# A change to a kernel

A Trainium2 kernel in raw Bass. Each change is traced through the code before it is run; then its result is given, and at the end why.

## The inputs

From the reference program:

~~~python
kernel_name = 'mk_seq_postln_d1_jaxref_r4_d1c03f'
~~~

The reference program's inputs, by name, type and shape:

~~~text
L0_attn_hidden_state: float32 [2, 1024, 512]
L0_attn_Wq: float32 [512, 512]
L0_attn_bq: float32 [512]
L0_attn_Wk: float32 [512, 128]
L0_attn_bk: float32 [128]
L0_attn_Wv: float32 [512, 128]
L0_attn_bv: float32 [128]
L0_attn_Wo: float32 [512, 512]
L0_attn_bo: float32 [512]
L0_ffn_gate_w: float32 [32, 512]
L0_ffn_w_gate_up: float32 [32, 512, 704]
L0_ffn_w_down: float32 [32, 352, 512]
L0_ffn_ws_gate_up: float32 [512, 1408]
L0_ffn_ws_down: float32 [704, 512]
~~~

## The kernel

This version passes the check below. Parts that the changes do not touch are left out, as marked.

~~~python
from contextlib import ExitStack
import concourse.bass as bass
from concourse import mybir
F32 = mybir.dt.float32
BF16 = mybir.dt.bfloat16
I32 = mybir.dt.int32
U32 = mybir.dt.uint32
ALU = mybir.AluOpType
ACT = mybir.ActivationFunctionType
AX = mybir.AxisListType
P = 128
NB, SEQ, H = 2, 1024, 512
T = NB * SEQ
HC = H // P
NH, NG, HD = 32, 8, 16
REP = NH // NG
KV = NG * HD
UNITS = NB * NG
QT = SEQ // P
BLK = 512
NBLK = T // BLK
BT = BLK // P
# ... lines 23 to 30 left out
E, K, G, TG = 32, 6, 8, 3
C = 96
SCALE = 16.0
I = 352
FT = [(0, 128), (128, 128), (256, 96)]
SI = 704
SFT = [(n * P, min(P, SI - n * P)) for n in range((SI + P - 1) // P)]
# ... lines 38 to 43 stand in the diff
def build(nc, x, Wq, bq, Wk, bk, Wv, bv, Wo, bo, gate_w, w_gate_up, w_down, ws_gate_up, ws_down, out):
    xf = x.rearrange("b s h -> (b s) h")
    of = out.rearrange("b s h -> (b s) h")
    q_parts = nc.dram_tensor("q_parts", (3, H, T), BF16).ap()
    k_parts = nc.dram_tensor("k_parts", (3, KV, T), BF16).ap()
    o_raw = nc.dram_tensor("o_raw", (UNITS, P, SEQ), F32).ap()
    inv_den = nc.dram_tensor("inv_den", (NB * NH, SEQ), F32).ap()
    x1_rows = nc.dram_tensor("x1_rows", (T, H), F32).ap()
    x1T_blocks = nc.dram_tensor("x1T_blocks", (NBLK, P, HC * BLK), F32).ap()
    total = nc.dram_tensor("total", (T + C, H), F32).ap()
    with ExitStack() as ctx:
        def sb(name, shape, dt, where=ctx):
            return where.enter_context(nc.sbuf_tensor(name, shape, dt))
        def sem(name):
            return ctx.enter_context(nc.semaphore(name))
        pair = [ctx.enter_context(nc.psum_tensor(f"pair{n}", [P, 1024], F32)) for n in range(4)]
        def bank(n):
            return pair[n // 2][:, (n % 2) * 512:(n % 2) * 512 + 512]
        ident = sb("ident", [P, P], F32)
        Wo_sb = sb("Wo_sb", [P, HC, H], F32)
        bo_bc = sb("bo_bc", [P, H], F32)
        gw_rows = sb("gw_rows", [E, H], F32)
        gwT = sb("gwT", [P, HC, E], F32)
        wsgu = sb("wsgu", [P, HC, 2 * SI], F32)
        wsd = sb("wsd", [P, NSF, H], F32)
        eps_col = sb("eps_col", [P, 1], F32)
# ... lines 70 to 114 left out
        before = sb("before", [P, P], BF16, st2)
# ... lines 116 to 130 left out
        pre1 = [sb(f"pre1_{k}", [P, H], F32, st3) for k in range(2)]
# ... lines 132 to 134 left out
        x1_out = [sb(f"x1_out{k}", [P, BT, H], F32, st3) for k in range(2)]
        x1T = [sb(f"x1T{k}", [P, HC, BLK], F32, st3) for k in range(2)]
        sb("room3", [P, ROOM3], F32, st3)
        num = [sb(f"num{k}", [P, HC, BLK], F32, st3) for k in range(2)]
        inv = [sb(f"inv{k}", [P, HC, BLK], F32, st3) for k in range(2)]
        x_res = [sb(f"x_res{k}", [P, BT, H], F32, st3) for k in range(2)]
# ... lines 141 to 143 left out
        wd = [sb(f"wd{k}", [P, len(FT), H], F32, st6) for k in range(2)]
        xg = [sb(f"xg{k}", [C, H], F32, st6) for k in range(GR)]
# ... lines 146 to 148 left out
        e_out = [sb(f"e_out{k}", [C, H], F32, st6) for k in range(2)]
        st4 = ExitStack()
        sx = [sb(f"sx{k}", [P, HC, BLK], F32, st4) for k in range(2)]
        sx_rows = sb("sx_rows", [P, BT, H], F32, st4)
        s_sig = [sb(f"s_sig{k}", [P, BLK], F32, st4) for k in range(2)]
        s_hid = sb("s_hid", [P, NSF, BLK], F32, st4)
        s_sum = [sb(f"s_sum{k}", [P, BT, H], F32, st4) for k in range(2)]
        st4.close()
        st7 = ExitStack()
        wgu += [sb(f"wgu{k}", [P, HC, 2 * I], F32, st7) for k in range(2, GR)]
# ... lines 159 to 169 stand in the diff
        w_loaded = sem("w_loaded")
        w2_loaded = sem("w2_loaded")
        consts_made = sem("consts_made")
        ones_made = sem("ones_made")
        pool_step = sem("pool_step")
        bias_ready = sem("bias_ready")
        x_loaded = [sem(f"x_loaded{k}") for k in range(2)]
        x_turned = sem("x_turned")
        xT_act = sem("xT_act")
        xT_dve = sem("xT_dve")
# ... lines 180 to 182 left out
        v_kept = sem("v_kept")
        part1 = sem("part1")
        full_ready = sem("full_ready")
# ... lines 186 to 189 left out
        gw_loaded = sem("gw_loaded")
        gw_turned = sem("gw_turned")
# ... lines 192 to 195 left out
        s_reduced = sem("s_reduced")
# ... lines 197 to 239 left out
        sx_loaded = [sem(f"sx_loaded{k}") for k in range(2)]
        sx1_loaded = sem("sx1_loaded")
        s_gate = sem("s_gate")
        s_up = sem("s_up")
        s_silu = sem("s_silu")
        s_hidden = sem("s_hidden")
# ... lines 246 to 254 left out
        gathered = [sem(f"gathered{k}") for k in range(GR)]
        xg_turned = sem("xg_turned")
        xgT_ready = sem("xgT_ready")
        e_up = sem("e_up")
        e_silu = sem("e_silu")
        e_hidden = sem("e_hidden")
# ... lines 261 to 273 stand in the diff
        JOBS = HC + 1
        def project_sync(sp):
            sp.dma_start(x_in[0][:], xf[0:BLK, :].rearrange("(t p) h -> p t h", p=P)).then_inc(x_loaded[0], 16)
            for dst, src in ((Wq_sb, Wq), (Wk_sb, Wk), (Wv_sb, Wv)):
                sp.dma_start(dst[:], src.rearrange("(c p) n -> p c n", p=P)).then_inc(w_loaded, 16)
            with nc.allow_non_contiguous_dma(reason="biases as columns"):
# ... lines 280 to 282 left out
            sp.dma_start(x_in[1][:], xf[BLK:2 * BLK, :].rearrange("(t p) h -> p t h", p=P)).then_inc(x_loaded[1], 16)
            sp.dma_start(gw_rows[:], gate_w).then_inc(gw_loaded, 16)
            sp.dma_start(Wo_sb[:], Wo.rearrange("(c p) n -> p c n", p=P)).then_inc(w2_loaded, 16)
            sp.dma_start(bo_bc[:], bo.rearrange("(a n) -> a n", a=1).broadcast_to([P, H])).then_inc(w2_loaded, 16)
            sp.dma_start(wsgu[:], ws_gate_up.rearrange("(c p) n -> p c n", p=P)).then_inc(w2_loaded, 16)
            full = SI // P
            sp.dma_start(wsd[:, 0:full, :],
                         ws_down[0:full * P, :].rearrange("(c p) n -> p c n", p=P)).then_inc(w2_loaded, 16)
            sp.dma_start(wsd[0:SI - full * P, full, :], ws_down[full * P:SI, :]).then_inc(w2_loaded, 16)
            for blk in range(NBLK):
                for j in range(JOBS):
                    m = JOBS * blk + j
                    sp.wait_ge(part3, m + 1)
                    tok = slice(blk * BLK, (blk + 1) * BLK)
                    dst = q_parts[:, j * P:(j + 1) * P, tok] if j < HC else k_parts[:, :, tok]
                    sp.dma_start(dst.rearrange("s p n -> p s n"), qk_split[m % 2][:]).then_inc(parts_stored[m % 2], 16)
                if blk == 2:
                    for k in range(2):
                        sp.wait_ge(parts_stored[k], 16 * (JOBS + 1))
                    load_unit(sp, 0, 0)
                    load_unit(sp, 1, 1)
                if blk + 2 < NBLK:
                    sp.wait_ge(x_turned, HC * (blk + 1))
                    rows = xf[(blk + 2) * BLK:(blk + 3) * BLK, :]
                    sp.dma_start(x_in[blk % 2][:], rows.rearrange("(t p) h -> p t h", p=P)).then_inc(x_loaded[blk % 2], 16)
        def project_pool(pool):
            nc.gpsimd.memset(ident[:], 0.0).then_inc(pool_step, 1)
# ... lines 310 to 313 left out
            nc.gpsimd.memset(eps_col[:], EPS).then_inc(consts_made, 1)
# ... lines 315 to 318 left out
            with pool.Fori(0, NB) as i:
                for m in range(2 * JOBS):
                    pool.wait_ge(rest_ready, 2 * JOBS * i + m + 3)
                    settle(pool)
                    nc.gpsimd.tensor_copy(qk_split[m % 2][:, 1, :], qk_rest[m % 2][:]).then_inc(part2, 1)
        def project_tensor(pe):
            pe.wait_ge(consts_made, 5)
            with pe.Fori(0, NB) as i:
                for k in range(2):
                    blk = 2 * i + k
                    pe.wait_ge(x_loaded[k], 16 * i + 16)
                    for c in range(HC):
                        pe.wait_ge(xT_act if c % 2 == 0 else xT_dve, 2 * blk + c // 2 + 1)
                        for t in range(BT):
                            last = nc.tensor.transpose(bank(c % 2)[:, t * P:(t + 1) * P],
                                                       x_in[k][:, t, c * P:(c + 1) * P], ident[:])
                        last.then_inc(x_turned, 1)
                    pe.wait_ge(w_loaded, 96)
                    pe.wait_ge(xT_act, 2 * blk + 3)
                    pe.wait_ge(xT_dve, 2 * blk + 3)
                    for j in range(JOBS):
                        pe.wait_ge(full_ready, JOBS * blk + j + 1)
                        w = Wq_sb[:, :, j * P:(j + 1) * P] if j < HC else Wk_sb[:]
                        for c in range(HC):
                            last = nc.tensor.matmul(bank(2 + j), w[:, c, :], xT[k][:, c, :], start=(c == 0), stop=(c == HC - 1))
                        last.then_inc(job_done, 1)
                    pe.wait_ge(v_kept, blk + 1)
                    for t in range(BT):
                        for c in range(HC):
                            last = nc.tensor.matmul(bank(7)[:, t * P:(t + 1) * P], xT[k][:, c, t * P:(t + 1) * P],
                                                    Wv_sb[:, c, :], start=(c == 0), stop=(c == HC - 1))
                    last.then_inc(v_done, 1)
        def project_scalar(act):
            act.sem_inc(xT_act, 1)
            act.sem_inc(full_ready, JOBS)
            act.wait_ge(bias_ready, 2)
            with act.Fori(0, NB) as i:
                for k in range(2):
                    blk = 2 * i + k
                    for c in (0, 2):
                        act.wait_ge(x_turned, HC * blk + c + 1)
                        act.wait_ge(v_done, blk + 1)
                        nc.scalar.activation(xT[k][:, c, :], bank(0), ACT.Copy).then_inc(xT_act, 1)
                    for j in range(JOBS):
                        m = JOBS * k + j
                        act.wait_ge(job_done, JOBS * blk + j + 1)
                        act.wait_ge(rest_ready, JOBS * blk + j + 1)
                        nc.scalar.activation(qk_full[m % 2][:], bank(2 + j), ACT.Identity, bias=bias_qk[:, j:j + 1],
                                             scale=HD ** -0.5 if j < HC else 1.0).then_inc(full_ready, 1)
                        act.wait_ge(full_ready, JOBS * blk + j + JOBS + 1)
                        act.wait_ge(parts_stored[m % 2], 16 * JOBS * i + 16 * (m // 2) + 16)
                        nc.scalar.activation(qk_split[m % 2][:, 0, :], qk_full[m % 2][:], ACT.Copy).then_inc(part1, 1)
        def project_vector(dve):
            dve.sem_inc(xT_dve, 1)
            dve.sem_inc(rest_ready, 2)
            nc.vector.memset(V_all[:], 1.0).then_inc(ones_made, 1)
            dve.wait_ge(w_loaded, 96)
            nc.vector.tensor_scalar(bias_qk[:, 0:HC], bias_in[:, 0:HC], HD ** -0.5, None, ALU.mult).then_inc(bias_ready, 1)
            nc.vector.tensor_copy(bias_qk[:, HC:HC + 1], bias_in[:, HC:HC + 1]).then_inc(bias_ready, 1)
            dve.sem_inc(v_kept, 1)
            dve.wait_ge(ones_made, 1)
            with dve.Fori(0, NB) as i:
                for k in range(2):
                    blk = 2 * i + k
                    for c in (1, 3):
                        dve.wait_ge(x_turned, HC * blk + c + 1)
                        dve.wait_ge(v_done, blk + 1)
                        nc.vector.tensor_copy(xT[k][:, c, :], bank(1)).then_inc(xT_dve, 1)
                    for j in range(JOBS):
                        m = JOBS * k + j
                        n = JOBS * blk + j
                        dve.wait_ge(part1, n + 1)
                        dve.wait_ge(full_ready, n + JOBS + 1)
                        nc.vector.tensor_tensor(qk_rest[m % 2][:], qk_full[m % 2][:], qk_split[m % 2][:, 0, :],
                                                ALU.subtract).then_inc(rest_ready, 1)
                        dve.wait_ge(rest_ready, n + 3)
                        dve.wait_ge(part2, n + 1)
                        nc.vector.tensor_tensor(qk_split[m % 2][:, 2, :], qk_rest[m % 2][:], qk_split[m % 2][:, 1, :],
                                                ALU.subtract).then_inc(part3, 1)
                    dve.wait_ge(v_done, blk + 3)
                    dst = V_all[:, bass.ds(i * NG, NG), k * BT:(k + 1) * BT, 0:HD].rearrange("p g t d -> p t g d")
# ... lines 400 to 405 stand in the diff
            return isinstance(e, int) and e in which
        def load_unit(sp, u, buf):
            b, g = u // NG, u % NG
            for s, (kp, qp) in enumerate(TERMS):
                rows = slice(s * HD, (s + 1) * HD)
                for qb in range(2):
                    sp.dma_start(Qa[buf][rows, qb, :, :],
                                 q_parts[qp, bass.ds(g * REP * HD, REP * HD), bass.ds(b * SEQ + qb * BLK, BLK)]
                                 .rearrange("(h d) n -> d h n", h=REP)).then_inc(qk_loaded[buf], 16)
                sp.dma_start(Ka[buf][rows, :], k_parts[kp, bass.ds(g * HD, HD), bass.ds(b * SEQ, SEQ)])\
                  .then_inc(qk_loaded[buf], 16)
        LOADS = 48 * len(TERMS)
        def by_units(eng, emit):
# ... lines 419 to 422 left out
            for u in range(13, UNITS):
                emit(u, u % 3, u // 3)
        def attend_sync(sp):
            for k in range(2):
                sp.wait_ge(parts_stored[k], 16 * (JOBS * NB + 1))
# ... lines 428 to 458 left out
        def attend_pool(pool):
            pool.sem_inc(max_ready, 2)
            pool.wait_ge(v_kept, NBLK + 1)
            def split_max(u, qb):
# ... lines 463 to 465 left out
                step = 3 * (2 * u + qb)
                nc.gpsimd.tensor_copy(max_split[qb][:, 0, :], max_full[qb][:]).then_inc(max_step, 1)
                pool.wait_ge(max_step, step + 1)
                settle(pool)
                nc.gpsimd.tensor_tensor(max_rest[:], max_full[qb][:], max_split[qb][:, 0, :], ALU.subtract).then_inc(max_step, 1)
                pool.wait_ge(max_step, step + 2)
                settle(pool)
                nc.gpsimd.tensor_copy(max_split[qb][:, 1, :], max_rest[:]).then_inc(max_step, 1)
                pool.wait_ge(max_step, step + 3)
                settle(pool)
                nc.gpsimd.tensor_tensor(max_split[qb][:, 2, :], max_rest[:], max_split[qb][:, 1, :],
                                        ALU.subtract).then_inc(max_ready, 1)
            def copy_V(u, k):
                nc.gpsimd.tensor_copy(V_unit[k][:].rearrange("p t d -> p (t d)"),
                                      V_all[:, bass.ds(u, 1), :, :].rearrange("p a t d -> p (a t d)")).then_inc(v_unit_ready, 1)
            for k in range(2):
                pool.sem_inc(max_rows[k], 48)
# ... lines 483 to 503 left out
        def score_half(pe, g, buf, n, half, round_):
            qb = n // NS
            n %= NS
            if half == 0:
                if n == 0 and qb == 0:
                    pe.wait_ge(qk_loaded[buf], LOADS * (round_ + 1))
                pe.wait_ge(s_reduced, NS * g + n + 1)
# ... lines 511 to 517 left out
        def turn_max(pe, g, qb, last=False):
            pe.wait_ge(s_reduced, NS * (g + 1) + (2 if last else 3))
            nc.tensor.transpose(pair[0][0:NS, 0:P], rowmax[qb][:], ident[:]).then_inc(max_turned, 1)
        def stream_half(pe, u, buf, round_, j):
# ... lines 522 to 524 left out
                score_half(pe, 2 * u + 1, buf, NS + NS - rest + i, j % 2, round_)
                return
            n = i - rest
            if j % 2 == 0 and n == 2:
                turn_max(pe, 2 * u + 1, 1)
            if j % 2 == 0 and n == NS + 2:
# ... lines 531 to 548 stand in the diff
                pe.wait_ge(exp_done, REP * (STEPS * u + s + 1))
                if s == 0:
                    pe.wait_ge(v_unit_ready, u + 1)
                if kt == 0 and not (known(u, 0) and s == 0):
                    pe.wait_ge(o_copied, 2 * u + qb)
                for h in range(REP):
                    last = nc.tensor.matmul(bank(7)[32 * h:32 * h + 32, :], V_unit[buf][:, kt, :],
                                            probs[s % 2][:, h, :], start=(kt == 0), stop=(kt == QT - 1),
                                            tile_position=(0, 32 * h))
                last.then_inc(pv_done, 1)
            def emit(u, buf, round_):
                first = known(u, 0)
                final = known(u, UNITS - 1)
                def st(s, h):
# ... lines 563 to 568 left out
                    mm = nc.tensor.matmul(bank(4 + (buf + n) % 3), Ka[buf][0:KM, kt * P:(kt + 1) * P],
# ... lines 570 to 574 left out
                for s in range(STEPS):
# ... lines 576 to 587 left out
                    if final and s == STEPS // 2 + LEAD - STEPS:
                        turn_max(pe, 2 * u + 1, 1, last=True)
            by_units(pe, emit)
            pv(UNITS - 1, STEPS - 1, (UNITS - 1) % 3)
        def attend_vector(dve):
            def maxima(g, qb, first=False):
                dve.wait_ge(max_turned, g + 1)
                for n in range(NS):
                    if n == 1 and not first:
                        keep_max(g - 1, 1 - qb)
                    dve.wait_ge(s_ready, NS * g + n + 1)
                    nc.vector.tensor_reduce(rowmax[qb][:, n:n + 1], pair[n % 2][:], AX.X, ALU.max).then_inc(s_reduced, 1)
            def keep_max(g, qb):
# ... lines 601 to 614 stand in the diff
            for qb in range(2):
                act.sem_inc(o_stored[qb], 16)
            def copy_o(u, qb):
                act.wait_ge(pv_done, STEPS * u + QT * (qb + 1))
                act.wait_ge(o_stored[qb], 16 * u + 16)
                nc.scalar.activation(o_sb[qb][:], bank(7), ACT.Copy).then_inc(o_copied, 1)
            def emit(u, buf, _):
                first = known(u, 0)
                for s in range(STEPS):
                    if not (first and s < 2):
                        act.wait_ge(pv_done, STEPS * u + s - 1)
                    for h in range(REP):
                        n = REP * s + h
                        act.wait_ge(st_ready, REP * STEPS * u + n + 1)
                        nc.scalar.activation(probs[s % 2][:, h, :], bank(4 + (buf + n) % 3), ACT.Exp).then_inc(exp_done, 1)
# ... lines 630 to 634 left out
            copy_o(UNITS - 1, 1)
# ... lines 636 to 645 left out
        def invert_den(dve, b):
            dve.wait_ge(den_loaded, 16 * (b + 1))
            nc.vector.reciprocal(den_c[b][:], den_c[b][:]).then_inc(den_inv, 1)
        def load_mix(sp, b, k):
# ... lines 650 to 652 left out
            for c in range(HC):
                rows = slice(b * NH + 8 * c, b * NH + 8 * c + 8)
                tok = slice(k * BLK, (k + 1) * BLK)
                sp.dma_start(num[k][:, c, :], heads[rows, 0:HD, tok]).then_inc(nd_loaded[k], 16)
# ... lines 657 to 669 left out
        def mix_piece(pool, b, i):
            k, i = i // (HC + BT), i % (HC + BT)
            if i < HC:
                pool.wait_ge(nd_loaded[k], ND * b + ND)
                nc.gpsimd.tensor_tensor(num[k][:, i, :], num[k][:, i, :], inv[k][:, i, :], ALU.mult).then_inc(mix_in, 1)
# ... lines 675 to 681 left out
        def mix_tensor(pe):
            pe.sem_inc(y_done, 2 * BT)
            pe.wait_ge(o_copied, 2 * UNITS)
            pe.wait_ge(gw_ready, 1)
            def project_tile(blk, k, t):
                pe.wait_ge(pre_done, BT * blk + t + 2 * BT - 1)
                for c in range(HC):
                    last = nc.tensor.matmul(bank(t % 2), num[k][:, c, t * P:(t + 1) * P], Wo_sb[:, c, :],
                                            start=(c == 0), stop=(c == HC - 1))
                last.then_inc(y_done, 1)
            def turn_tile(blk, k, t):
                pe.wait_ge(x1_done, BT * blk + t + 1)
                pe.wait_ge(x1T_kept, BT * blk + t + 1)
                for c in range(HC):
                    last = nc.tensor.transpose(bank(2 + t % 2)[:, c * P:(c + 1) * P], x1_out[k][:, t, c * P:(c + 1) * P], ident[:])
                last.then_inc(x1_turned, 1)
            def logit_tile(b, t):
# ... lines 699 to 701 left out
                for c in range(HC):
                    last = nc.tensor.matmul(bank(4)[:, t * E:(t + 1) * E], x1T[t // BT][:, c, t % BT * P:(t % BT + 1) * P],
                                            gwT[:, c, :], start=(c == 0), stop=(c == HC - 1))
                if t == 2 * BT - 1:
                    last.then_inc(logit_done, 1)
# ... lines 707 to 747 left out
        def mix_scalar(act):
# ... lines 749 to 753 left out
            with act.Fori(0, NB) as b:
                for k in range(2):
                    blk = 2 * b + k
                    def std(t):
                        n = BT * blk + t
                        act.wait_ge(mv_done, n + 1)
                        nc.scalar.activation(std1[t % 2][:, 0:1], mv1[t % 2][:, 1:2], ACT.Sqrt, bias=eps_col[:],
                                             scale=1.0).then_inc(std_done, 1)
# ... lines 762 to 779 left out
        def route_pool(pool):
# ... lines 781 to 803 left out
            pool.dma_start(total[T:T + C, :], zero_rows[:]).then_inc(spare_stored, 16)
        def route_vector(dve):
# ... lines 806 to 812 left out
            def choose(dst, values, width, nth, seg):
                for t in range(TT):
                    last = nc.vector.max(out=top8[:, t, :], in_=values[:, t, :])
# ... lines 816 to 873 left out
        def route_tensor(pe):
            pe.wait_ge(sel_ready, 1)
            chosen = sel_bf[:].rearrange("p t e -> p (t e)")
            nc.tensor.matmul(bank(7), all_ones[:], chosen, start=True, stop=True).then_inc(counts_done, 1)
            nc.tensor.matmul(bank(6), before[:], chosen, start=True, stop=True).then_inc(pos_done, 1)
        def shared_sync(sp):
            def load_T(blk):
                sp.wait_ge(s_up, NSF * blk + 1)
                sp.wait_ge(x1T_stored[blk % 2], 16 * (blk // 2) + 32)
                sp.dma_start(sx[blk % 2][:].rearrange("p c n -> p (c n)"), x1T_blocks[blk]).then_inc(sx_loaded[blk % 2], 16)
            def load_rows(blk):
                sp.wait_ge(s_added, BT * blk + BT)
                sp.dma_start(sx_rows[:], x1_rows[blk * BLK:(blk + 1) * BLK, :].rearrange("(t p) h -> p t h", p=P))\
                  .then_inc(sx1_loaded, 16)
            sp.wait_ge(mix_in, HC * NBLK)
            sp.wait_ge(pre_done, BT * (NBLK + 1))
# ... lines 890 to 898 left out
                load_wgu(sp, e, e)
                load_wd(sp, e, e)
            for blk in range(1, NBLK):
                if blk > 1:
                    load_T(blk)
                load_rows(blk)
# ... lines 905 to 924 stand in the diff
                    for f, (f0, fn) in enumerate(SFT):
                        last = nc.tensor.matmul(bank(4 + t % 2), s_hid[0:fn, f, t * P:(t + 1) * P], wsd[0:fn, f, :],
                                                start=(f == 0), stop=(f == NSF - 1))
                    last.then_inc(s_down, 1)
        def table_experts(step):
            n = SLOT_EXPERTS * (step - FIRST_TABLE_STEP)
            return range(n, n + SLOT_EXPERTS) if 0 <= n < E else ()
        TABLES_MADE = FIRST_TABLE_STEP + E // SLOT_EXPERTS
        def slot_table(pe, e):
            pe.wait_ge(hot_ready, e + 1)
            for t in range(TT):
                last = nc.tensor.matmul(bank(6)[0:C, 6 * e:6 * e + 6], onehot[e % 2][:, t, :], facts[:, e, t, :],
                                        start=(t == 0), stop=(t == TT - 1))
            last.then_inc(table_done, 1)
        def onehots(dve, e):
            dve.wait_ge(table_done, e + 1)
            col = slot_of[:, e, :].rearrange("p (t c) -> p t c", c=1)
            nc.vector.tensor_tensor(onehot[e % 2][:], iota_c[:], col.broadcast_to([P, TT, C]), ALU.is_equal)\
              .then_inc(hot_ready, 1)
        def shared_silu(act, blk, f):
            fn = SFT[f][1]
            act.wait_ge(s_gate, NSF * blk + f + 1)
            act.wait_ge(s_hidden, NSF * blk + f + 1)
            nc.scalar.activation(s_sig[f % 2][0:fn, :], bank(f % 2)[0:fn, :], ACT.Silu).then_inc(s_silu, 1)
        def shared_scalar(act):
            for blk in range(NBLK):
                for f in range(NSF):
# ... lines 952 to 954 left out
                act.dma_start(total[blk * BLK:(blk + 1) * BLK, :].rearrange("(t p) h -> p t h", p=P),
                              s_sum[blk % 2][:]).then_inc(s_stored[blk % 2], 16)
        def shared_hidden(dve, blk, f):
            fn = SFT[f][1]
            dve.wait_ge(s_silu, NSF * blk + f + 1)
            dve.wait_ge(s_up, NSF * blk + f + 2 * NSF + 1)
            if f == 0:
                dve.wait_ge(s_down, BT * blk + BT)
            nc.vector.tensor_tensor(s_hid[0:fn, f, :], s_sig[f % 2][0:fn, :], bank(2 + f % 2)[0:fn, :],
                                    ALU.mult).then_inc(s_hidden, 1)
        def shared_vector(dve):
            for blk in range(NBLK):
                k = blk % 2
                for f in range(NSF):
# ... lines 969 to 978 stand in the diff
                    dve.wait_ge(s_down, BT * blk + t + BT + 1)
                    nc.vector.tensor_tensor(s_sum[k][:, t, :], bank(4 + t % 2), sx_rows[:, t, :], ALU.add).then_inc(s_added, 1)
        def slot_rows(dve):
            dve.wait_ge(table_done, E + 2)
            nc.vector.tensor_copy(table[:], bank(6)[0:C, 0:6 * E].rearrange("p (e s) -> p e s", s=6)).then_inc(table_kept, 1)
# ... lines 984 to 991 left out
            link(nc.vector.scalar_tensor_tensor(out=slot_src[:], in0=table[:, :, 1], scalar=float(P), in1=table[:, :, 0],
                                                op0=ALU.mult, op1=ALU.add))
            link(nc.vector.tensor_copy(slot_src_i[:], slot_src[:]))
            link(nc.vector.tensor_scalar(table[:, :, 5], table[:, :, 5], -1.0, 1.0, ALU.mult, ALU.add))
            link(nc.vector.scalar_tensor_tensor(out=slot_src[:], in0=table[:, :, 5], scalar=spare_row[:, 0:1], in1=slot_src[:],
                                                op0=ALU.mult, op1=ALU.add))
            link(nc.vector.tensor_copy(slot_dst_i[:], slot_src[:]))
        SLOT_STEPS = 7
        def load_wgu(sp, e, k):
            src = w_gate_up[e] if isinstance(e, int) else w_gate_up[bass.ds(e, 1), :, :].rearrange("a k n -> (a k) n")
            sp.dma_start(wgu[k][:], src.rearrange("(c p) n -> p c n", p=P)).then_inc(wgu_loaded[k], 16)
        def load_wd(sp, e, k):
            src = w_down[e] if isinstance(e, int) else w_down[bass.ds(e, 1), :, :].rearrange("a k n -> (a k) n")
# ... lines 1005 to 1015 left out
        def experts_sync(sp):
# ... lines 1017 to 1025 left out
            sp.wait_ge(s_up, NSF * (NBLK + 2))
            sp.wait_ge(s_hidden, NSF * NBLK + 2)
# ... lines 1028 to 1075 left out
        def experts_tensor(pe):
            pe.wait_ge(s_added, TT + BT)
            pe.wait_ge(s_hidden, NSF * NBLK + 2)
            pe.wait_ge(table_kept, 1)
            def turn(e, k, r):
# ... lines 1081 to 1083 left out
                for c in range(HC):
                    last = nc.tensor.transpose(bank(0)[:, c * C:(c + 1) * C], xg[k][:, c * P:(c + 1) * P], ident[0:C, 0:C])
                last.then_inc(xg_turned, 1)
            def up(e, k, r):
# ... lines 1088 to 1091 left out
                for b0, off in ((1 + k % 2, 0), (3 + k % 2, I)):
                    for f, (f0, fn) in enumerate(FT):
                        for c in range(HC):
                            last = nc.tensor.matmul(bank(b0)[0:fn, f * C:(f + 1) * C], wgu[k][:, c, off + f0:off + f0 + fn],
                                                    xgT[k % 2][:, c, :], start=(c == 0), stop=(c == HC - 1))
                last.then_inc(e_up, 1)
            def down(e, k, r):
# ... lines 1099 to 1102 left out
                for f, (f0, fn) in enumerate(FT):
                    last = nc.tensor.matmul(bank(5 + k % 2)[0:C, :], e_hid[k % 2][0:fn, f, :], wd[k][0:fn, f, :],
                                            start=(f == 0), stop=(f == len(FT) - 1))
                last.then_inc(e_down, 1)
# ... lines 1107 to 1139 left out
        def experts_vector(dve):
            def hidden(e, k, r):
# ... lines 1142 to 1144 left out
                nc.vector.tensor_tensor(e_hid[k % 2][:, 0:2, :], e_sig[k % 2][:, 0:2, :],
                                        bank(3 + k % 2)[:, 0:2 * C].rearrange("p (f n) -> p f n", f=2),
                                        ALU.mult).then_inc(e_hidden, 1)
                nc.vector.tensor_tensor(e_hid[k % 2][0:FT[2][1], 2, :], e_sig[k % 2][0:FT[2][1], 2, :],
                                        bank(3 + k % 2)[0:FT[2][1], 2 * C:3 * C], ALU.mult).then_inc(e_hidden, 1)
            def scale(e, k, r):
# ... lines 1151 to 1153 left out
                    dve.wait_ge(scattered, 16 * (e - 1))
                nc.vector.tensor_scalar(e_out[k % 2][:], bank(5 + k % 2)[0:C, :], w_col[k][:, 0:1], None,
                                        ALU.mult).then_inc(e_scaled, 1)
            def emit(e, k, r):
                if not known(e, E - 1):
                    hidden(e + 1, (k + 1) % GR, r)
# ... lines 1160 to 1208 stand in the diff
            project_sync(sp)
            attend_sync(sp)
            mix_sync(sp)
            shared_sync(sp)
            experts_sync(sp)
            finish_sync(sp)
# ... lines 1215 to 1222 left out
        def _(pe):
            pe.sem_inc(v_done, 2)
            project_tensor(pe)
            attend_tensor(pe)
            pe.sem_inc(s_up, 2 * NSF)
            pe.sem_inc(s_down, BT)
            pe.sem_inc(table_done, 2)
# ... lines 1230 to 1233 left out
        def _(act):
            for k in range(2):
                act.sem_inc(parts_stored[k], 16)
# ... lines 1237 to 1244 left out
        def _(dve):
            project_vector(dve)
            attend_vector(dve)
            mix_vector(dve)
            dve.sem_inc(s_hidden, 2)
            dve.sem_inc(s_added, BT)
            for k in range(2):
                dve.sem_inc(s_stored[k], 16)
# ... lines 1253 to 1259 stand in the diff
        "L0_ffn_ws_down"]
def kernel(**inputs):
    import numpy as np
    import concourse.bacc as bacc
    from concourse.bass_utils import run_bass_kernel_spmd as run
    nc = bacc.Bacc("TRN2", target_bir_lowering=False, num_devices=1)
# ... lines 1266 to 1270 left out
    args.append(nc.dram_tensor("out_0", (NB, SEQ, H), F32, kind="ExternalOutput").ap())
    build(nc, *args)
    return run(nc, [arrays], core_ids=[0]).results[0]["out_0"]
~~~

## The check

Each version is built for the chip and then run in the instruction-level simulator with its race detector on. The run must end, and the outputs must be finite and agree with the reference within bounds. A version can fail by a data race, a semaphore race, a deadlock, NaN or inf, wrong values, a read of memory that it has not written, or a refusal by the build. The simulator fills memory that was never written with NaN and refuses most reads of bytes that still belong to an earlier tile.

## Change 1, to the kernel above

~~~diff
--- before.py
+++ after.py
@@ -38,6 +38,7 @@
 NSF = len(SFT)
 SLOT_EXPERTS = 2
 FIRST_TABLE_STEP = 4
+FP, FR = 2, 4
 EPS = 1e-5
 ROOM1, ROOM3 = 2048, 256
 GR = 4
@@ -159,11 +160,13 @@
         wd += [sb(f"wd{k}", [P, len(FT), H], F32, st7) for k in range(2, GR)]
         st7.close()
         st5 = ExitStack()
-        f_in = [sb(f"f_in{k}", [P, BT, H], F32, st5) for k in range(2)]
-        f_out = [sb(f"f_out{k}", [P, BT, H], F32, st5) for k in range(2)]
-        stats2 = [sb(f"stats2_{k}", [P, 6], F32, st5) for k in range(2)]
-        mv2 = [sb(f"mv2_{k}", [P, 2], F32, st5) for k in range(2)]
-        std2 = [sb(f"std2_{k}", [P, 2], F32, st5) for k in range(2)]
+        f_in = [sb(f"f_in{k}", [P, FP, H], F32, st5) for k in range(FR)]
+        f_out = [sb(f"f_out{k}", [P, FP, H], F32, st5) for k in range(FR)]
+        stats2 = [sb(f"stats2_{k}", [P, FP, 6], F32, st5) for k in range(2)]
+        mv2 = [sb(f"mv2_{k}", [P, FP, 2], F32, st5) for k in range(2)]
+        std2 = [sb(f"std2_{k}", [P, FP, 1], F32, st5) for k in range(2)]
+        inv2 = [sb(f"inv2_{k}", [P, FP, 1], F32, st5) for k in range(2)]
+        shift2 = [sb(f"shift2_{k}", [P, FP, 1], F32, st5) for k in range(2)]
         st5.close()
         st6.close()
         st2.close()
@@ -261,13 +264,15 @@
         e_down = sem("e_down")
         e_scaled = sem("e_scaled")
         scattered = sem("scattered")
-        f_loaded = [sem(f"f_loaded{k}") for k in range(2)]
+        f_loaded = [sem(f"f_loaded{k}") for k in range(FR)]
         f_stats = sem("f_stats")
         f_mv = sem("f_mv")
         f_std = sem("f_std")
         f_inv = sem("f_inv")
-        f_done = sem("f_done")
-        f_stored = [sem(f"f_stored{k}") for k in range(2)]
+        f_shift = sem("f_shift")
+        f_even = sem("f_even")
+        f_odd = sem("f_odd")
+        f_stored = [sem(f"f_stored{k}") for k in range(FR)]
         waited = {e.engine: sem(f"waited_{n}") for n, e in (("pool", nc.gpsimd), ("dve", nc.vector), ("sp", nc.sync))}
         def settle(eng):
             eng.sem_inc(waited[eng.engine], 1)
@@ -400,6 +405,7 @@
                     nc.vector.tensor_tensor(dst, bank(7).rearrange("p (t g d) -> p t g d", t=BT, g=NG),
                                             bv_bc[:].rearrange("p (a g d) -> p a g d", a=1, g=NG).broadcast_to([P, BT, NG, HD]),
                                             ALU.add).then_inc(v_kept, 1)
+            dve.sem_inc(s_reduced, 2)
             dve.wait_ge(gw_turned, 1)
             nc.vector.tensor_copy(gwT[:], bank(7)[:, 0:HC * E].rearrange("p (c e) -> p c e", c=HC)).then_inc(gw_ready, 1)
         def known(e, *which):
@@ -531,18 +537,22 @@
                 turn_max(pe, 2 * u + 2, 0)
             score_half(pe, 2 * u + 2 + n // NS, (buf + 1) % 3, n, j % 2, round_ + (buf + 1) // 3)
         def attend_tensor(pe):
-            pe.wait_ge(full_ready, JOBS * (NBLK + 1))
-            pe.wait_ge(v_kept, NBLK + 1)
-            pe.wait_ge(gw_loaded, 16)
-            for c in range(HC):
-                last = nc.tensor.transpose(bank(7)[:, c * E:(c + 1) * E], gw_rows[:, c * P:(c + 1) * P], ident[0:E, 0:E])
-            last.then_inc(gw_turned, 1)
+            pe.wait_ge(xT_act, 2 * NBLK + 1)
+            pe.wait_ge(xT_dve, 2 * NBLK + 1)
+            pe.wait_ge(full_ready, JOBS * NBLK + 2)
             pe.sem_inc(max_turned, 2)
             for n in range(S_PER_STEP * LEAD):
                 if n == NS + 2:
                     turn_max(pe, 0, 0)
                 for half in range(2):
                     score_half(pe, n // NS, 0, n, half, 0)
+                if n == 1:
+                    pe.wait_ge(v_kept, NBLK + 1)
+                    pe.wait_ge(gw_loaded, 16)
+                    for c in range(HC):
+                        last = nc.tensor.transpose(bank(7)[:, c * E:(c + 1) * E], gw_rows[:, c * P:(c + 1) * P], ident[0:E, 0:E])
+                    last.then_inc(gw_turned, 1)
+            pe.wait_ge(full_ready, JOBS * (NBLK + 1))
             pe.wait_ge(gw_ready, 1)
             def pv(u, s, buf):
                 qb, kt = s // QT, s % QT
@@ -601,14 +611,13 @@
                 dve.wait_ge(max_turned, g + 3)
                 dve.wait_ge(max_ready, g + 1)
                 nc.vector.tensor_copy(max_full[qb][:], pair[0][0:NS, 0:P]).then_inc(max_kept, 1)
-            dve.sem_inc(s_reduced, 2)
             maxima(0, 0, True)
             with dve.Fori(0, UNITS - 3) as u:
                 maxima(2 * u + 1, 1)
                 maxima(2 * u + 2, 0)
             for g in range(2 * UNITS - 5, 2 * UNITS):
                 maxima(g, g % 2)
-                if g == 2 * UNITS - 5:
+                if g == 2 * UNITS - 4:
                     invert_den(dve, 0)
             keep_max(2 * UNITS - 1, 1)
         def attend_scalar(act):
@@ -905,20 +914,26 @@
         def shared_tensor(pe):
             pe.wait_ge(x1T_kept, TT + 2)
             pe.wait_ge(pre_done, TT + 2 * BT)
+            def gate_up(blk, f):
+                k = blk % 2
+                f0, fn = SFT[f]
+                if f == 0:
+                    pe.wait_ge(sx_loaded[k], 16 * (blk // 2) + 16)
+                pe.wait_ge(s_hidden, NSF * blk + f + 1)
+                for dst, off, done in ((bank(f % 2), 0, s_gate), (bank(2 + f % 2), SI, s_up)):
+                    for c in range(HC):
+                        last = nc.tensor.matmul(dst[0:fn, :], wsgu[:, c, off + f0:off + f0 + fn], sx[k][:, c, :],
+                                                start=(c == 0), stop=(c == HC - 1))
+                    last.then_inc(done, 1)
+                if blk == 0 and f == 1:
+                    route_tensor(pe)
+                for e in table_experts(NSF * blk + f):
+                    slot_table(pe, e)
             for blk in range(NBLK):
-                k = blk % 2
-                pe.wait_ge(sx_loaded[k], 16 * (blk // 2) + 16)
-                for f, (f0, fn) in enumerate(SFT):
-                    pe.wait_ge(s_hidden, NSF * blk + f + 1)
-                    for dst, off, done in ((bank(f % 2), 0, s_gate), (bank(2 + f % 2), SI, s_up)):
-                        for c in range(HC):
-                            last = nc.tensor.matmul(dst[0:fn, :], wsgu[:, c, off + f0:off + f0 + fn], sx[k][:, c, :],
-                                                    start=(c == 0), stop=(c == HC - 1))
-                        last.then_inc(done, 1)
-                    if blk == 0 and f == 0:
-                        route_tensor(pe)
-                    for e in table_experts(NSF * blk + f):
-                        slot_table(pe, e)
+                for f in range(0 if blk == 0 else 1, NSF):
+                    gate_up(blk, f)
+                if blk + 1 < NBLK:
+                    gate_up(blk + 1, 0)
                 pe.wait_ge(s_hidden, NSF * blk + NSF + 2)
                 for t in range(BT):
                     pe.wait_ge(s_added, BT * blk + t + BT - 1)
@@ -969,10 +984,13 @@
                     step = NSF * blk + f
                     if step == TABLES_MADE + 1:
                         slot_rows(dve)
-                    for e in table_experts(step + 1):
+                    for e in table_experts(step + 1) if f < NSF - 1 else ():
                         onehots(dve, e)
                     if step > 0:
                         shared_hidden(dve, blk, f)
+                    if f == NSF - 1:
+                        for e in table_experts(step + 1):
+                            onehots(dve, e)
                 dve.wait_ge(sx1_loaded, 16 * blk + 16)
                 dve.wait_ge(s_stored[k], 16 * (blk // 2) + 16)
                 for t in range(BT):
@@ -1160,49 +1178,66 @@
                 scale(e, k, r)
             hidden(0, 0, 0)
             by_rounds(dve, emit)
+        def piece_rows(a, n):
+            return a[bass.ds(n * (FP * P), FP * P), :].rearrange("(t p) h -> p t h", p=P)
         def finish_sync(sp):
             sp.wait_ge(scattered, 16 * E)
             sp.wait_ge(s_added, TT + BT)
             with sp.Fori(0, NB) as b:
-                for k in range(2):
-                    sp.wait_ge(f_done, 2 * BT * b + BT * k + BT)
-                    rows = bass.ds((2 * b + k) * BLK, BLK)
-                    sp.dma_start(f_in[k][:], total[rows, :].rearrange("(t p) h -> p t h", p=P)).then_inc(f_loaded[k], 16)
-            for k in range(2):
+                for k in range(FR):
+                    n = FR * b + k
+                    sp.wait_ge(f_even, n + 1)
+                    sp.wait_ge(f_odd, n + 1)
+                    sp.dma_start(f_in[k][:], piece_rows(total, n)).then_inc(f_loaded[k], 16)
+            for k in range(FR):
                 sp.wait_ge(f_stored[k], 16 * (NB + 1))
         def finish_vector(dve):
             with dve.Fori(0, NB) as b:
-                for k in range(2):
+                def stats(k):
+                    n = FR * b + k
                     dve.wait_ge(f_loaded[k], 16 * b + 16)
+                    for t in range(FP):
+                        nc.vector.bn_stats(stats2[k % 2][:, t, :], f_in[k][:, t, :]).then_inc(f_stats, 1)
+                    dve.wait_ge(f_stats, FP * n + FP)
+                    settle(dve)
+                    for t in range(FP):
+                        nc.vector.bn_aggr(mv2[k % 2][:, t, :], stats2[k % 2][:, t, :]).then_inc(f_mv, 1)
+                stats(0)
+                for k in range(FR):
+                    n = FR * b + k
+                    if k + 1 < FR:
+                        stats(k + 1)
+                    dve.wait_ge(f_std, n + 1)
+                    dve.wait_ge(f_odd, n + FR - 1)
+                    nc.vector.reciprocal(inv2[k % 2][:], std2[k % 2][:]).then_inc(f_inv, 1)
+                    dve.wait_ge(f_inv, n + 1)
+                    nc.vector.scalar_tensor_tensor(out=shift2[k % 2][:], in0=mv2[k % 2][:, :, 0:1], scalar=-1.0, in1=inv2[k % 2][:],
+                                                   op0=ALU.mult, op1=ALU.mult).then_inc(f_shift, 1)
                     dve.wait_ge(f_stored[k], 16 * b + 16)
-                    def stats(t):
-                        n = BT * (2 * b + k) + t
-                        nc.vector.bn_stats(stats2[t % 2][:], f_in[k][:, t, :]).then_inc(f_stats, 1)
-                        dve.wait_ge(f_stats, n + 1)
-                        settle(dve)
-                        nc.vector.bn_aggr(mv2[t % 2][:], stats2[t % 2][:]).then_inc(f_mv, 1)
-                    stats(0)
-                    for t in range(BT):
-                        n = BT * (2 * b + k) + t
-                        if t + 1 < BT:
-                            stats(t + 1)
-                        dve.wait_ge(f_std, n + 1)
-                        nc.vector.reciprocal(std2[t % 2][:, 1:2], std2[t % 2][:, 0:1]).then_inc(f_inv, 1)
-                        dve.wait_ge(f_inv, n + 1)
-                        nc.vector.tensor_scalar(f_out[k][:, t, :], f_in[k][:, t, :], mv2[t % 2][:, 0:1], std2[t % 2][:, 1:2],
-                                                ALU.subtract, ALU.mult).then_inc(f_done, 1)
+                    nc.vector.tensor_scalar(f_out[k][:, 0, :], f_in[k][:, 0, :], mv2[k % 2][:, 0, 0:1], inv2[k % 2][:, 0, :],
+                                            ALU.subtract, ALU.mult).then_inc(f_even, 1)
         def finish_scalar(act):
-            for k in range(2):
+            act.sem_inc(f_odd, FR)
+            for k in range(FR):
                 act.sem_inc(f_stored[k], 16)
             with act.Fori(0, NB) as b:
-                for k in range(2):
-                    for t in range(BT):
-                        act.wait_ge(f_mv, BT * (2 * b + k) + t + 1)
-                        nc.scalar.activation(std2[t % 2][:, 0:1], mv2[t % 2][:, 1:2], ACT.Sqrt, bias=eps_col[:],
-                                             scale=1.0).then_inc(f_std, 1)
-                    act.wait_ge(f_done, 2 * BT * b + BT * k + 3 * BT)
-                    rows = bass.ds((2 * b + k) * BLK, BLK)
-                    act.dma_start(of[rows, :].rearrange("(t p) h -> p t h", p=P), f_out[k][:]).then_inc(f_stored[k], 16)
+                def deviation(k):
+                    n = FR * b + k
+                    act.wait_ge(f_mv, FP * n + FP)
+                    nc.scalar.activation(std2[k % 2][:], mv2[k % 2][:, :, 1:2], ACT.Sqrt, bias=eps_col[:], scale=1.0)\
+                        .then_inc(f_std, 1)
+                deviation(0)
+                for k in range(FR):
+                    n = FR * b + k
+                    if k + 1 < FR:
+                        deviation(k + 1)
+                    act.wait_ge(f_shift, n + 1)
+                    act.wait_ge(f_stored[k], 16 * b + 16)
+                    nc.scalar.activation(f_out[k][:, 1, :], f_in[k][:, 1, :], ACT.Identity, bias=shift2[k % 2][:, 1, :],
+                                         scale=inv2[k % 2][:, 1, :]).then_inc(f_odd, 1)
+                    act.wait_ge(f_even, n + FR + 1)
+                    act.wait_ge(f_odd, n + FR + 1)
+                    act.dma_start(piece_rows(of, n), f_out[k][:]).then_inc(f_stored[k], 16)
         block = ctx.enter_context(nc.Block())
         @block.sync
         def _(sp):
@@ -1253,7 +1288,7 @@
             route_vector(dve)
             shared_vector(dve)
             experts_vector(dve)
-            dve.sem_inc(f_done, 2 * BT)
+            dve.sem_inc(f_even, FR)
             finish_vector(dve)
 _INS = ["L0_attn_hidden_state", "L0_attn_Wq", "L0_attn_bq", "L0_attn_Wk", "L0_attn_bk", "L0_attn_Wv", "L0_attn_bv",
         "L0_attn_Wo", "L0_attn_bo", "L0_ffn_gate_w", "L0_ffn_w_gate_up", "L0_ffn_w_down", "L0_ffn_ws_gate_up",
~~~

### Trace

1. Hunks in order.
 - Constants: `FP, FR = 2, 4`.
 - `st5`: `f_in`, `f_out` become four buffers of `[P, 2, H]`; `stats2`, `mv2`, `std2` gain a piece axis; `inv2`, `shift2` are new.
 - Semaphores: `f_loaded`, `f_stored` become four each; `f_done` is replaced by `f_shift`, `f_even`, `f_odd`.
 - `project_vector`: `dve.sem_inc(s_reduced, 2)` moves ahead of the `gw_turned` wait.
 - `attend_tensor`: two scores (banks 0 to 3) go before the gate transposes in bank 7.
 - `attend_vector`: the old increment is removed; `invert_den(dve, 0)` moves from g = 27 to g = 28.
 - `shared_tensor`: `gate_up(blk + 1, 0)` precedes the down products of `blk`; `route_tensor` moves to f = 1.
 - `shared_vector`: at f = 5 the onehots follow `shared_hidden`.
 - Finish: pieces of 256 rows, with half of each on ScalarE.
 - The DVE block: `dve.sem_inc(f_even, FR)`.

2. Space. `f_in` was 2·4·512·4 = 16384 bytes and is now 4·2·512·4 = 16384; `f_out` is the same. The small tiles take 2·(48+16+8+8+8) = 176 bytes. The `st7` tiles closed just before, at the same start, took 2·11264 + 2·6144 = 34816, above the new 32944. So the peak does not grow, and those older bytes are released by `sp.wait_ge(scattered, 16 * E)`, which stands before the first `f_in` load. The later writers of `stats2`, `std2` and `f_out` all follow an `f_loaded`. Six semaphores are added net.

3. Can the early scores write a bank that is still being read? Score n = 0 uses pair 0 (banks 0, 1), n = 1 pair 1 (banks 2, 3). Bank 0 is read by `xT_act` copies: 1 initial + 2 per block gives 9 after four blocks, and the wait is `2 * NBLK + 1` = 9. Bank 1 likewise through `xT_dve`. Banks 2 and 3 hold jobs 0 and 1; `full_ready` starts at 5, and job 1 of block 3 makes it 5+15+2 = 22, which is `JOBS * NBLK + 2`. Banks 4 to 6 are untouched until after the new `pe.wait_ge(full_ready, JOBS * (NBLK + 1))` = 25. All four banks are clear.

4. Can the new order hang? DVE waits `gw_turned` before its maxima; PE gives it after n = 1. Scores 0 and 1 need `s_reduced` 1 and 2, supplied by the moved increment before that DVE wait. Score 2 needs 3, the first reduction, which comes after the `gwT` copy; PE has then already issued the transposes. Unit 0's operands are requested by `load_unit(sp, 0, 0)` at block 2, and `score_half` waits `qk_loaded`. The transposes wait `v_kept` for bank 7, and the `pv` products wait `gw_ready`. The lead loop must reach n = 1: it contains `n == NS + 2`, so it is evidently longer, though its constants are left out.

5. Does DVE's first `rowmax` write now start too soon? It follows `gw_turned`, which follows `v_kept` = 5, the last DVE result of project; before that DVE had waited `part1`, `part2` and `full_ready` for every job. Project's compute is therefore over.

6. `invert_den(dve, 0)` still runs once; its `den_loaded` wait is unchanged. Whether the sync queue waits on `den_inv` before unit 14's loads lies in lines 428 to 458, left out. Nothing printed makes a cycle.

7. Shared gate-up ahead. NSF = 6 and `s_hidden` starts at 2. `gate_up(1, 0)` waits 7, so five hiddens, f = 0..4, are done. Its banks 0 and 2 were last used by f = 4, whose silu and multiply are then complete. ACT and DVE may still read banks 1 and 3 for f = 5: different banks.

8. Is `sx` loaded in time without a cycle? `gate_up(2, 0)` stands before down(1) and needs `load_T(2)`. On the sync queue that follows `load_rows(1)`, which waits `s_added` 8: initial 4 plus block 0's four adds, available. `gate_up(3, 0)` needs `load_T(3)`, after `load_rows(2)` at `s_added` 12, block 1's adds; PE issued down(1) earlier. Is `load_T`'s own wait weak? For blk = 2 it is `s_up` 13, only one gate-up past the initial 12. The preceding `s_added` 8 covers it, since block 0's down products need all its hiddens. So `sx[0]` is no longer read.

9. `s_hid` is single. `shared_hidden(blk + 1, 0)` waits `s_down` for `BT * (blk + 1) + BT`, all of down(blk). The early gate-up does not need that hidden, so PE reaches down(blk). `gate_up(blk + 1, 1)` comes after it.

10. Tables. Step 6 = (1, 0) has experts 4 and 5; PE wants `hot_ready` 5 and 6 before down(0). DVE makes them at step 5, after `shared_hidden(0, 5)` and before its `s_down` waits. They need `table_done` 5 and 6, meaning experts up to 3, which PE did after gate_up(0, 5) with onehots from DVE step 4. No cycle. Steps 12 and 18 repeat the pattern. `slot_rows` at step 21 needs 34; tables end at step 19, (3, 1).

11. `route_tensor` at f = 1: `gate_up(0, 1)` waits `s_hidden` 2, the initial value raised before `route_vector`. Banks 1 and 3 are released by `x1T_kept` and `pre_done` at the head of `shared_tensor`. Step 2, which needs hidden(0, 0), comes after the route products, so DVE's route results do not depend on it.

12. Finish counts, n = 4b + k. Loads 0 to 3 pass on the initial 4; n = 4 waits both at 5, so both halves of piece 0 have left `f_in[0]`. n = 7 waits 8, piece 3. Stores wait `f_even` and `f_odd` at n + 5, exactly piece n. Final `f_stored` = 16·3 = 48 = 16 + two stores.

13. Two-deep slots. `inv2`, `shift2` for n reuse n − 2: DVE waits `f_odd` n + 3 = 4 + (n − 1), so ScalarE has finished n − 2. `std2`: ACT writes n after waiting `f_shift` n − 1, which follows reciprocal n − 2. `mv2`: ACT's read of n − 2 was awaited through `f_std` n − 1, and DVE's own read precedes the `f_stats` wait and `settle(dve)`. The Trainium skill's vector page warns that DVE needs a wait for its own read-after-write. Here `f_stats`, `f_std` and `f_inv` supply those waits.

14. Progress for n = 2: DVE issues stats(3), waits `f_std` 3. ACT's deviation(2) is at the start of its k = 1, after store 0, which needs even(0) and odd(0); both precede. DVE then waits `f_odd` 5, odd(0), done. At b = 1, stats(0) needs load 4, released by piece 0. No hang.

15. Arithmetic and operands. `shift2` = −mean·inv; ScalarE computes inv·x + shift, equal to (x − mean)·inv. The skill's ScalarE page allows scale and bias as `[P, 1]` pointers. `[P, 2, 1]` shapes agree in the sqrt, reciprocal and product; `piece_rows` covers 8·256 = 2048 rows.

16. Weighing: no fault was met. The riskiest new access is the early score write into banks 2 and 3, closed by `pe.wait_ge(full_ready, JOBS * NBLK + 2)`. The remaining doubt is unprinted sync order around `den_inv`. The forecast is that the version passes.

Verdict before the run: it passes the check (chance of passing: 87 in 100).

### Result

The version passed the check.

## Why change 1 passed

A near version deadlocked:

~~~text
DeadlockException: Deadlock detected!
simulate(): machine quiescent with 22 timeline(s) still parked — deadlock:
  core 0 I-151: parked on SemWait { wait: SyncWait { sync_type: semaphore, id: 134, ant_name: Some("max_ready"), wait_mode: sem_ge_imm, wait_value: Some(3), wait_reg: None }, receive_overhead_ns: 0 }
  core 0 I-1862: parked on SemWait { wait: SyncWait { sync_type: semaphore, id: 130, ant_name: Some("s_reduced"), wait_mode: sem_ge_imm, wait_value: Some(1), wait_reg: None }, receive_overhead_ns: 29 }
[cut]
~~~

From that version to this one:

~~~diff
--- before.py
+++ after.py
@@ -406,4 +406,5 @@
                                             bv_bc[:].rearrange("p (a g d) -> p a g d", a=1, g=NG).broadcast_to([P, BT, NG, HD]),
                                             ALU.add).then_inc(v_kept, 1)
+            dve.sem_inc(s_reduced, 2)
             dve.wait_ge(gw_turned, 1)
             nc.vector.tensor_copy(gwT[:], bank(7)[:, 0:HC * E].rearrange("p (c e) -> p c e", c=HC)).then_inc(gw_ready, 1)
@@ -611,5 +612,4 @@
                 dve.wait_ge(max_ready, g + 1)
                 nc.vector.tensor_copy(max_full[qb][:], pair[0][0:NS, 0:P]).then_inc(max_kept, 1)
-            dve.sem_inc(s_reduced, 2)
             maxima(0, 0, True)
             with dve.Fori(0, UNITS - 3) as u:
~~~

The likeliest place to break is the new order in `attend_tensor`. PE now issues scores 0 and 1 before the gate transposes that give `gw_turned`. In `score_half`, half 0 does `pe.wait_ge(s_reduced, NS * g + n + 1)`, so those scores need `s_reduced` at 1 and 2.

In the near version `dve.sem_inc(s_reduced, 2)` stood in `attend_vector`, behind `dve.wait_ge(gw_turned, 1)`. DVE waited for PE's transposes, while PE waited for DVE's first increment. The message shows the PE side of that cycle: I-1862 is parked on `s_reduced` with value 1. Its DVE partner is cut from the message, but the code fixes it. The parked `max_ready` wait of 3 is likely a consequence, since no maxima could be made.

In this version the increment precedes the `gw_turned` wait. Scores 0 and 1 pass on the 2, PE issues the transposes, and DVE copies `gwT` and starts the reductions. Score 2 needs 3, which the first reduction supplies. The rule comes from the code: a credit must stand ahead of any wait for work that its consumer issues behind its own wait for that credit.

The early writes are safe too: `xT_act` and `xT_dve` at 9 free banks 0 and 1, and `full_ready` at 22 frees banks 2 and 3.

The trace in hindsight. Step 4 decided it: it names the cycle and the moved increment that breaks it. Step 3 covers the PSUM banks correctly.

Step 5 is false where it calls `v_kept` = 5 "the last DVE result of project": the `gwT` copy with `gw_ready` comes later in `project_vector`. The first `rowmax` write is still safe, though that copy need not be over, because the copy writes a different tile.

Step 4's loop length and step 6's order around `den_inv` rested on left-out lines. The pass shows that no hang arose there in the simulator; a run on the chip is not run.

To carry over. When work on one engine is moved ahead of the signal another engine waits for, check that the starting increments the moved work needs are issued before that other engine's wait.
